# A change to a kernel

A Trainium2 kernel in Tile for eight cores. Each change is traced through the code before it is run; then its result is given, and at the end why.

## The inputs

From the reference program:

~~~python
kernel_name = 'mk_seq_postln_d1_jaxref_r8_f17f9a'
~~~

The reference program's inputs, by name, type and shape, before any split over the cores:

~~~text
L0_attn_x: bfloat16 [1, 1024, 512]
L0_attn_wq: bfloat16 [512, 4096]
L0_attn_wk: bfloat16 [512, 1024]
L0_attn_wv: bfloat16 [512, 1024]
L0_attn_wo: bfloat16 [4096, 512]
L0_ffn_ln_w: bfloat16 [512]
L0_ffn_gate_w: bfloat16 [1792, 512]
L0_ffn_up_w: bfloat16 [1792, 512]
L0_ffn_down_w: bfloat16 [512, 1792]
~~~

## The kernel

This version passes the check below.

~~~python
import numpy as np
import ml_dtypes
import concourse.bass as bass
from concourse import mybir
BF = mybir.dt.bfloat16
F32 = mybir.dt.float32
ALU = mybir.AluOpType
ACTF = mybir.ActivationFunctionType
ET = mybir.EngineType
T, HID, HD, NH = 1024, 512, 128, 4
GROUPS = [list(range(8))]
IT = 112
RMS_EPS = 1e-5
LN_EPS = 1e-5
SCALE = float(1.0 / np.sqrt(HD))
RL_LO, RL_HI = float(np.exp(-60.0)), float(np.exp(40.0))
T0 = (5, 0)
NT = (3, 5)
M = (48, 80)
def input_shard_spec():
    c = ("core_a", "core_b", "hbm")
    return {
        "L0_attn_wq": (None, c),
        "L0_attn_wk": (None, c),
        "L0_attn_wv": (None, c),
        "L0_attn_wo": (c, None),
        "L0_ffn_gate_w": (c, None),
        "L0_ffn_up_w": (c, None),
        "L0_ffn_down_w": (None, c),
    }
def _rope_tables():
    THETA, FACTOR, HI_FF, LO_FF, ORIG_MAX = (500000.0, 8.0, 4.0, 1.0, 1024)
    inv = 1.0 / THETA ** (np.arange(0, HD, 2, dtype=np.float64) / HD)
    wavelen = 2.0 * np.pi / inv
    low_wl = ORIG_MAX / LO_FF
    high_wl = ORIG_MAX / HI_FF
    smooth = (ORIG_MAX / wavelen - LO_FF) / (HI_FF - LO_FF)
    scaled = np.where(wavelen > low_wl, inv / FACTOR, inv)
    mid = (wavelen <= low_wl) & (wavelen >= high_wl)
    scaled = np.where(mid, (1 - smooth) * inv / FACTOR + smooth * inv, scaled)
    inv = scaled.astype(np.float32)
    pos = np.arange(T, dtype=np.float32)
    fr = pos[:, None] * inv[None, :]
    emb = np.concatenate([fr, fr], axis=-1)
    return np.cos(emb).T.copy(), np.sin(emb).T.copy()
def _sel():
    sel = np.zeros((128, 5, 80), np.float32)
    for p in range(128):
        for t in range(5):
            sel[p, t, 16 * t + p % 16] = 1.0
    return sel.reshape(128, 400).astype(ml_dtypes.bfloat16)
def kernel(tc, ins, outs):
    nc = tc.nc
    out = outs[0]
    x = ins["L0_attn_x"]
    cos_np, sin_np = _rope_tables()
    sin_np[64:128] *= -1.0
    tab = nc.inline_tensor(
        np.concatenate([cos_np, sin_np], axis=1).astype(ml_dtypes.bfloat16), name="ropetab"
    )
    cst = nc.inline_tensor(_sel(), name="constmats")
    with (
        tc.sbuf_pool(name="w", bufs=1) as wp,
        tc.sbuf_pool(name="pt", bufs=4) as pp,
        tc.sbuf_pool(name="tmp", bufs=2) as tp,
        tc.psum_pool(name="ps_s", bufs=2) as ps_s,
        tc.psum_pool(name="ps_o", bufs=2) as ps_o,
        tc.psum_pool(name="ps_m", bufs=2) as ps_m,
    ):
        warm = wp.tile([128, 512], BF, name="warm")
        nc.vector.memset(warm[:], 0.0)
        warm2 = wp.tile([128, 1], BF, name="warm2")
        ident_t = wp.tile([128, 128], BF, name="ident")
        ident = ident_t[:]
        mask_t = wp.tile([128, 128], BF, name="mask")
        mask = mask_t[:]
        sel = wp.tile([128, 5, 80], BF, name="sel")
        x_sb = wp.tile([128, 8, HID], BF, name="x_sb")
        wq = wp.tile([128, 4, 512], BF, name="wq")
        wk = wp.tile([128, 4, 128], BF, name="wk")
        wv = wp.tile([128, 4, 128], BF, name="wv")
        wo = wp.tile([128, 4, 512], BF, name="wo")
        tabs = wp.tile([128, 2, T], BF, name="tabs")
        gw = wp.tile([IT, 2, HID], BF, name="gw")
        uw = wp.tile([IT, 2, HID], BF, name="uw")
        dw = wp.tile([128, 4, 2 * IT], BF, name="dw")
        lnw = wp.tile([128, 4], BF, name="lnw")
        xres = [wp.tile([M[c], HID], BF, name=f"xres{c}") for c in range(2)]
        nc.gpsimd.memset(ident, 1.0)
        nc.gpsimd.affine_select(
            ident, ident, pattern=[[1, 128]], compare_op=ALU.is_equal, fill=0.0, base=0, channel_multiplier=-1
        )
        nc.gpsimd.memset(mask, 1.0)
        nc.gpsimd.affine_select(
            mask, mask, pattern=[[1, 128]], compare_op=ALU.is_ge, fill=0.0, base=0, channel_multiplier=-1
        )
        slab = wp.tile([128, 2816], BF, name="slab")
        wall = wp.tile([128, 8, 2816], BF, name="wall")
        pieces = (((0, 1), (2,)), ((0, 1, 2, 3, 4),))
        send = [[wp.tile([128, len(p), HID], BF, name=f"send{c}{i}") for i, p in enumerate(pieces[c])] for c in (0, 1)]
        recv = [[wp.tile([128, len(p), HID], BF, name=f"recv{c}{i}") for i, p in enumerate(pieces[c])] for c in (0, 1)]
        RW = (HID, HID + 16)
        res = [wp.tile([M[c], RW[c]], BF, name=f"res{c}") for c in range(2)]
        gat = [wp.tile([M[c], 8, RW[c]], BF, name=f"gat{c}") for c in range(2)]
        rls = wp.tile([128, NH, 8], F32, name="rls")
        bad = wp.tile([128, 32], F32, name="bad")
        badc = wp.tile([128, 1], BF, name="badc")
        ones = wp.tile([128, 80], BF, name="ones")
        flag_f = wp.tile([1, 1], F32, name="flag_f")
        flag = wp.tile([1, 1], mybir.dt.int32, name="flag")
        nc.gpsimd.memset(ones[:], 1.0)
        nc.gpsimd.memset(res[1][:, HID:], 0.0)
        mhalf = wp.tile([80, 1], F32, name="mhalf")
        nc.gpsimd.memset(mhalf[:], -0.5)
        lnwc = wp.tile([128, 4], F32, name="lnwc")
        v1 = wp.tile([128, 8, 129], BF, name="v1")
        nc.gpsimd.memset(v1[:, :, 128:129], 1.0)
        nc.gpsimd.memset(slab[64:128, 1792:2816], 0.0)
        xT = wp.tile([128, 4, T], BF, name="xT")
        kq = wp.tile([128, 1 + NH, T], BF, name="kq")
        aT = [wp.tile([128, NH, 128 * NT[c]], BF, name=f"aT{c}") for c in range(2)]
        shared = [wall[:], gat[0][:], gat[1][:]] + [r[:] for rc in recv for r in rc]
        cx = {}
        with (
            tc.collective(replica_groups=GROUPS, shared_outs=shared, sems=6) as cc,
            tc.manual_schedule(engines={ET.PE, ET.SP, ET.Activation}),
        ):
            cx["cc"], cx["sems"] = cc, cc.sems
            xv = x[0].rearrange("(t p) h -> p t h", p=128)
            tabv = tab[:, :].rearrange("p (c t) -> p c t", c=2)
            def load_x(eng, t, n=1):
                eng.dma_start(out=x_sb[:, t : t + n, :], in_=xv[:, t : t + n, :])
            load_x(nc.sync, 0)
            load_x(nc.scalar, 1)
            load_x(nc.sync, 2)
            load_x(nc.scalar, 3)
            nc.sync.dma_start(out=wk[:], in_=ins["L0_attn_wk"].rearrange("(p k) n -> p k n", p=128))
            nc.scalar.dma_start(out=wq[:], in_=ins["L0_attn_wq"].rearrange("(p k) n -> p k n", p=128))
            nc.sync.dma_start(out=tabs[:, :, 0:512], in_=tabv[:, :, 0:512])
            load_x(nc.sync, 4, 2)
            load_x(nc.sync, 6, 2)
            nc.sync.dma_start(out=wv[:], in_=ins["L0_attn_wv"].rearrange("(p k) n -> p k n", p=128))
            nc.sync.dma_start(out=tabs[:, :, 512:1024], in_=tabv[:, :, 512:1024])
            def load_gu():
                nc.sync.dma_start(out=lnw[:], in_=ins["L0_ffn_ln_w"].rearrange("(k p) -> p k", p=128))
                nc.gpsimd.tensor_scalar_mul(lnwc[:], lnw[:], float((1.0 + RMS_EPS) ** -0.5))
                nc.sync.dma_start(out=gw[:], in_=ins["L0_ffn_gate_w"].rearrange("(k p) n -> p k n", p=IT))
                nc.sync.dma_start(out=uw[:], in_=ins["L0_ffn_up_w"].rearrange("(k p) n -> p k n", p=IT))
            def load_dw():
                nc.sync.dma_start(out=dw[:], in_=ins["L0_ffn_down_w"].rearrange("(k p) n -> p k n", p=128))
            def load_rest():
                nc.sync.dma_start(out=wo[:], in_=ins["L0_attn_wo"].rearrange("(k p) n -> p k n", p=128))
                nc.sync.dma_start(out=sel[:], in_=cst[:, :].rearrange("p (t m) -> p t m", t=5))
                pid = nc.sync.partition_id()
                xr = x[0].rearrange("(m r) h -> m r h", r=8)
                for c in (1, 0):
                    nc.sync.dma_start(
                        out=xres[c][:],
                        in_=xr[16 * T0[c] : 16 * T0[c] + M[c], bass.ds(pid, 1), :].rearrange("m r h -> m (r h)"),
                    )
            nc.scalar.activation(warm2[:], warm[:, 0:1], ACTF.Exp)
            pw = ps_m.tile([128, 512], F32, name="psm")
            for _ in range(5):
                nc.tensor.matmul(pw[:], warm[:, 0:128], warm[:], start=True, stop=True)
            st = {}
            def xtr(t):
                pool, name = ((ps_s, "pss"), (ps_m, "psm"), (ps_s, "pss"), (ps_o, "pso"))[t // 2]
                pt = pool.tile([128, 4, 128], BF, name=name)
                for k in range(4):
                    nc.tensor.transpose(pt[:, k, :], x_sb[:, t, k : HID : 4], ident)
                if t in (0, 2, 3):
                    nc.vector.tensor_copy(xT[:, :, bass.ts(t, 128)], pt[:])
                else:
                    nc.scalar.copy(xT[:, :, bass.ts(t, 128)], pt[:])
            def proj_rope(i, half, psum, pool_t1=False):
                pool, name = psum
                raw = tp.tile([128, 2, 512], BF, name="raw")
                t1 = tp.tile([128, 2, 512], BF, name="t1")
                t2 = tp.tile([128, 2, 512], BF, name="t2")
                for b in range(2):
                    ii, hf = (i + b, half) if half is not None else (i, b)
                    ps = pool.tile([128, 512], F32, name=name)
                    for k in range(4):
                        w = wk[:, k, :] if ii == 0 else wq[:, k, 128 * ii - 128 : 128 * ii]
                        nc.tensor.matmul(ps[:], w, xT[:, k, bass.ts(hf, 512)], start=k == 0, stop=k == 3)
                    cos, sin = (tabs[:, a, bass.ts(hf, 512)] for a in range(2))
                    nc.scalar.copy(raw[:, b], ps[:])
                    (nc.gpsimd if pool_t1 else nc.vector).tensor_mul(t1[:, b], raw[:, b], cos)
                    nc.vector.tensor_mul(t2[0:64, b], raw[64:128, b], sin[64:128])
                    nc.vector.tensor_mul(t2[64:128, b], raw[0:64, b], sin[0:64])
                    nc.vector.tensor_add(kq[:, ii, bass.ts(hf, 512)], t1[:, b], t2[:, b])
            def vproj(g):
                pv = ps_m.tile([128, 4, 128], F32, name="psm")
                for t in range(4):
                    for k in range(4):
                        nc.tensor.matmul(
                            pv[:, t, :], xT[:, k, bass.ts(4 * g + t, 128)], wv[:, k, :], start=k == 0, stop=k == 3
                        )
                nc.scalar.copy(v1[:, 4 * g : 4 * g + 4, 0:128], pv[:])
            def slab_gu(wi, wt):
                pt = ps_m.tile([128, 4, 2, IT], BF, name="psm")
                for k in range(4):
                    for i in range(2):
                        nc.tensor.transpose(pt[:, k, i, :], wt[:, i, bass.ts(k, 128)], ident[0:IT, 0:IT])
                nc.vector.tensor_copy(
                    slab[:, 896 * wi : 896 * wi + 896], pt[:].rearrange("p k a b -> p (k a b)")
                )
            def slab_d():
                pt = ps_s.tile([IT, 2, 512], BF, name="pss")
                for i in range(2):
                    for k in range(4):
                        nc.tensor.transpose(pt[:, i, bass.ts(k, 128)], dw[:, k, bass.ts(i, IT)], ident)
                nc.vector.tensor_copy(slab[0:IT, 1792:2816], pt[:].rearrange("p a b -> p (a b)"))
            def gather_w():
                cc, sems = cx["cc"], cx["sems"]
                inc = cc.remote_dma_broadcast_einops(
                    wall[:], slab[:], remote_sem=sems[0], repeat="R p c -> S p R c"
                )
                cc.wait_inc(sems[0], inc, acquire=[wall[:]])
            PLAN = {
                1: (
                    ([(0, 0, 0, 0, 4), (1, 0, 1, 1, 3)], (0, 4, 2)),
                    (
                        [(0, 0, 2, 2, 2), (0, 2, 3, 3, 1), (0, 3, 0, 4, 1)]
                        + [(1, 0, 4, 4, 1), (1, 1, 1, 4, 1), (1, 2, 2, 4, 1), (1, 3, 3, 4, 1)],
                        (0, 2, 3),
                    ),
                ),
                0: (
                    ([(0, 0, 0, 5, 3), (1, 0, 1, 5, 3)], None),
                    ([(0, 0, 2, 5, 3), (1, 0, 3, 5, 3)], None),
                    ([(0, 0, 4, 5, 3), (1, 0, 5, 5, 3)], (3, 1, 1)),
                    ([(0, 0, 6, 6, 2), (0, 2, 7, 7, 1)], (0, 2, 2)),
                ),
            }
            def s_group(c, h, g):
                if g == 0:
                    st[c, h] = dict(P=pp.tile([128, 2816], BF, name="P"), at={}, tot=0)
                d = st[c, h]
                blocks, diag = PLAN[c][g]
                ps = ps_s.tile([128, 2, 512], F32, name="pss")
                n0 = sum(b[4] for b in blocks if b[0] == 0)
                n1 = sum(b[4] for b in blocks if b[0] == 1)
                for bank, o, j, t, n in blocks:
                    nc.tensor.matmul(
                        ps[:, bank, 128 * o : 128 * (o + n)], kq[:, 0, bass.ts(j, 128)],
                        kq[:, 1 + h, 128 * t : 128 * (t + n)], start=True, stop=True,
                    )
                    for i in range(n):
                        d["at"][j, t + i] = d["tot"] + 128 * (n0 * bank + o + i)
                dst = d["P"][:, d["tot"] : d["tot"] + 128 * (n0 + n1)]
                if n0 == n1:
                    dst, src = dst.rearrange("p (b q) -> p b q", b=2), ps[:, :, 0 : 128 * n0]
                else:
                    src = ps[:].rearrange("p a b -> p (a b)")[:, 0 : 128 * (n0 + n1)]
                nc.scalar.activation(dst, src, ACTF.Exp, scale=SCALE)
                if diag:
                    o, step, n = diag
                    o = d["tot"] + 128 * o
                    blk = d["P"][:, o : o + 128 * step * n].rearrange("p (b q) -> p b q", b=n)[:, :, 0:128]
                    nc.vector.tensor_mul(blk, blk, mask.unsqueeze(1).to_broadcast([128, n, 128]))
                d["tot"] += 128 * (n0 + n1)
            def av(c, h, ts):
                d = st[c, h]
                if "an" not in d:
                    d["an"] = pp.tile([128, 5, 128], BF, name="an")
                n, t0 = len(ts), ts[0]
                po = ps_o.tile([128, 3, 129], F32, name="pso")
                for i, ti in enumerate(ts):
                    t = T0[c] + ti
                    for j in range(t + 1):
                        o = d["at"][j, t]
                        nc.tensor.matmul(po[:, i, :], d["P"][:, o : o + 128], v1[:, j, :], start=j == 0, stop=j == t)
                rl = rls[:, h, T0[c] + t0 : T0[c] + t0 + n]
                nc.vector.reciprocal(rl, po[:, 0:n, 128])
                nc.vector.tensor_mul(
                    d["an"][:, t0 : t0 + n, :], po[:, 0:n, 0:128], rl.unsqueeze(2).to_broadcast([128, n, 128])
                )
            def tr(c, h, ts, psum=(ps_m, "psm")):
                pt = psum[0].tile([128, 5, 128], BF, name=psum[1])
                n = len(ts)
                for i, t in enumerate(ts):
                    nc.tensor.transpose(pt[:, i, :], st[c, h]["an"][:, t, :], ident)
                nc.vector.tensor_copy(
                    aT[c][:, h, 128 * ts[0] : 128 * (ts[0] + n)], pt[:, 0:n, :].rearrange("p a b -> p (a b)")
                )
            def oproj(c, t):
                po = ps_m.tile([128, 512], F32, name="psm")
                for h in range(NH):
                    nc.tensor.matmul(
                        po[:], aT[c][:, h, bass.ts(t, 128)], wo[:, h, :], start=h == 0, stop=h == NH - 1
                    )
                i = [t in p for p in pieces[c]].index(True)
                dst = send[c][i][:, t - pieces[c][i][0], :]
                if c == 0 and t == 2:
                    nc.vector.tensor_copy(dst[:, 0:256], po[:, 0:256])
                    nc.scalar.copy(dst[:, 256:512], po[:, 256:512])
                elif t % 2 == 0:
                    nc.vector.tensor_copy(dst, po[:])
                else:
                    nc.scalar.copy(dst, po[:])
                if t == pieces[c][i][-1]:
                    cc, sem = cx["cc"], cx["sems"][1 + (2 if c == 1 else i)]
                    inc = cc.remote_dma_broadcast_einops(
                        recv[c][i][:].rearrange("p t h -> p (t h)"),
                        send[c][i][:].rearrange("p t h -> p (t h)"),
                        remote_sem=sem,
                        rearrange="R (a S) c -> S (R a) c",
                    )
                    cc.wait_inc(sem, inc, acquire=[recv[c][i][:]])
            def ln_stats(halves, m):
                s6 = tp.tile([80, 2, 6], F32, name="s6")
                for i in range(2):
                    nc.vector.bn_stats(s6[0:m, i], halves[i])
                mv = tp.tile([80, 2], F32, name="mv")
                nc.vector.bn_aggr(mv[0:m], s6[0:m])
                return mv
            def ln_scale(mv, m, rms, pool_nb=False):
                rs = tp.tile([80, 1], F32, name=f"rs{rms}")
                eps = LN_EPS * RMS_EPS / (1.0 + RMS_EPS) if rms else LN_EPS
                vv = tp.tile([80, 1], F32, name=f"vv{rms}")
                nc.vector.tensor_scalar_add(vv[0:m], mv[0:m, 1:2], eps)
                nc.gpsimd.tensor_tensor(rs[0:m], vv[0:m], mhalf[0:m], op=ALU.pow)
                nb = tp.tile([80, 1], F32, name=f"nb{rms}")
                if pool_nb:
                    nc.gpsimd.tensor_scalar(nb[0:m], rs[0:m], mv[0:m, 0:1], -1.0, op0=ALU.mult, op1=ALU.mult)
                else:
                    nc.vector.scalar_tensor_tensor(
                        nb[0:m], rs[0:m], -1.0, mv[0:m, 0:1], op0=ALU.mult, op1=ALU.mult
                    )
                return rs, nb
            def ln_apply(dst, halves, mv, rs, nb, m, both):
                for i in (1, 0):
                    d = dst[:, bass.ts(i, 256)]
                    if i == 0 and both:
                        nc.vector.tensor_scalar(
                            d, halves[0], mv[0:m, 0:1], rs[0:m], op0=ALU.subtract, op1=ALU.mult
                        )
                    else:
                        nc.scalar.activation(d, halves[i], ACTF.Identity, scale=rs[0:m], bias=nb[0:m])
            fs = [{}, {}]
            def ysum(c):
                m = M[c]
                if c == 1:
                    py_t = ps_m.tile([128, 2, 256], F32, name="psm")
                    halves = [py_t[0:m, i] for i in range(2)]
                else:
                    halves = []
                    for i in range(2):
                        py_t = ps_o.tile([128, 256], F32, name="pso")
                        halves.append(py_t[0:m, :])
                for i in range(2):
                    py, cs = halves[i], bass.ts(i, 256)
                    nc.tensor.matmul(py, ident[0:m, 0:m], xres[c][:, cs], start=True, stop=False)
                    for k, p in enumerate(pieces[c]):
                        for b, t in enumerate(p):
                            nc.tensor.matmul(
                                py, sel[:, t, 0:m], recv[c][k][:, b, cs], start=False, stop=t == NT[c] - 1
                            )
                mv = ln_stats(halves, m)
                fs[c].update(halves=halves, mv=mv, rms=ln_scale(mv, m, 1, c == 1), ln=ln_scale(mv, m, 0, c == 1))
            def apply(c, what):
                m, f = M[c], fs[c]
                t = tp.tile([80, HID], BF, name=what)
                rs, nb = f["rms" if what == "nx" else "ln"]
                ln_apply(t[0:m], f["halves"], f["mv"], rs, nb, m, c == 0 and what == "nx")
                f[what] = t
            def nxtr(c):
                m = M[c]
                pt = ps_s.tile([128, 4, 128], BF, name="pss")
                for k in range(4):
                    nc.tensor.transpose(pt[:, k, 0:m], fs[c]["nx"][0:m, bass.ts(k, 128)], ident[0:m, 0:m])
                nxT = tp.tile([128, 4, 80], BF, name="nxT")
                nc.vector.tensor_mul(
                    nxT[:, :, 0:m], pt[:, :, 0:m], lnwc[:].unsqueeze(2).to_broadcast([128, 4, m])
                )
                fs[c]["nxT"] = nxT
                fs[c]["hT"] = tp.tile([128, 16, 80], BF, name="hT")
            def gateup(c, q):
                m = M[c]
                nxT, hT = fs[c]["nxT"], fs[c]["hT"]
                if c == 1:
                    pg_t = ps_s.tile([128, 2, 512], F32, name="pss")
                    pg = pg_t[:, :, 0 : 4 * m]
                else:
                    pool, name = ((ps_s, "pss"), (ps_o, "pso"))[q // 2]
                    pg_t = pool.tile([128, 2, 192], F32, name=name)
                    pg = pg_t[:]
                for i in range(4):
                    r, ii = (4 * q + i) // 2, i % 2
                    for w in range(2):
                        for k in range(4):
                            o = 896 * w + k * 224 + ii * IT
                            nc.tensor.matmul(
                                pg[:, w, i * m : i * m + m], wall[:, r, o : o + 128], nxT[:, k, 0:m],
                                start=k == 0, stop=k == 3,
                            )
                g, u = pg[0:IT, 0, :], pg[0:IT, 1, :]
                th = tp.tile([IT, 320], F32, name="th")
                nc.scalar.activation(th[:, 0 : 4 * m], g, ACTF.Silu)
                nc.vector.tensor_mul(
                    hT[0:IT, 4 * q : 4 * q + 4, 0:m],
                    th[:, 0 : 4 * m].rearrange("p (a b) -> p a b", a=4),
                    u.rearrange("p (a b) -> p a b", a=4),
                )
            def down(c, q):
                m = M[c]
                if q == 0:
                    pool, name = ((ps_s, "pss"), (ps_m, "psm"))[c]
                    fs[c]["pd"] = pool.tile([128, 4, 128], F32, name=name)
                pd = fs[c]["pd"]
                for i in range(4 * q, 4 * q + 4):
                    for hc in range(4):
                        o = 1792 + 512 * (i % 2) + 128 * hc
                        nc.tensor.matmul(
                            pd[:, hc, 0:m], wall[0:IT, i // 2, o : o + 128], fs[c]["hT"][0:IT, i, 0:m],
                            start=i == 0 and hc == 0, stop=i == 15 and hc == 3, skip_group_check=True,
                        )
                if q == 3:
                    yT = tp.tile([128, 4, 80], BF, name="yT")
                    nc.vector.tensor_copy(yT[:, :, 0:m], pd[:, :, 0:m])
                    fs[c]["yT"] = yT
            def back(c):
                m = M[c]
                pool, name = ((ps_o, "pso"), (ps_m, "psm"))[c]
                halves = []
                for i in range(2):
                    pf_t = pool.tile([128, 256], F32, name=name)
                    pf = pf_t[0:m, :]
                    halves.append(pf)
                    nc.tensor.matmul(
                        pf, ident[0:m, 0:m], fs[c]["z"][0:m, bass.ts(i, 256)], start=True, stop=False,
                        skip_group_check=True,
                    )
                for i in range(2):
                    for b in range(2):
                        nc.tensor.matmul(
                            halves[i][:, bass.ts(b, 128)], fs[c]["yT"][:, 2 * i + b, 0:m], ident, start=False,
                            stop=b == 1, skip_group_check=True,
                        )
                mv = ln_stats(halves, m)
                ln_apply(res[c][:, 0:HID], halves, mv, *ln_scale(mv, m, 0), m, True)
                cc, sem = cx["cc"], cx["sems"][4 + c]
                inc = cc.remote_dma_broadcast_einops(gat[c][:], res[c][:], remote_sem=sem, repeat="R p c -> S p R c")
                cc.wait_inc(sem, inc, acquire=[gat[c][:]])
                ov = out[0].rearrange("(m r) h -> m r h", r=8)
                nc.sync.dma_start(out=ov[16 * T0[c] : 16 * T0[c] + m], in_=gat[c][:, :, 0:HID])
            def count_bad():
                r = rls[:].rearrange("p a b -> p (a b)")
                nc.vector.tensor_scalar(bad[:], r, RL_LO, None, op0=ALU.is_ge)
                nc.vector.scalar_tensor_tensor(bad[:], r, RL_HI, bad[:], op0=ALU.is_le, op1=ALU.mult)
                nc.vector.tensor_scalar(bad[:], bad[:], -1.0, 1.0, op0=ALU.mult, op1=ALU.add)
                with nc.allow_low_precision("a count: only whether it is zero matters"):
                    nc.vector.tensor_reduce(badc[:], bad[:], op=ALU.add, axis=mybir.AxisListType.X)
                pb = ps_m.tile([80, 1], F32, name="psm")
                nc.tensor.matmul(pb[:], ones[:], badc[:], start=True, stop=True)
                nc.vector.tensor_copy(res[1][:, HID : HID + 1], pb[:])
            def any_bad():
                nc.vector.tensor_reduce(
                    flag_f[:], gat[1][0:1, :, HID : HID + 1], op=ALU.add, axis=mybir.AxisListType.XY
                )
                nc.vector.tensor_scalar(flag_f[:], flag_f[:], 0.5, None, op0=ALU.is_ge)
                nc.vector.tensor_copy(flag[:], flag_f[:])
            def safe_attention(c, h):
                for ti in range(NT[c]):
                    t = T0[c] + ti
                    w = 128 * (t + 1)
                    ps = ps_s.tile([128, 2, 512], F32, name="pss")
                    for b in range((w + 511) // 512):
                        n = min(512, w - 512 * b)
                        nc.tensor.matmul(
                            ps[:, b, 0:n], kq[:, 1 + h, bass.ts(t, 128)], kq[:, 0, 512 * b : 512 * b + n],
                            start=True, stop=True,
                        )
                    sc = tp.tile([128, T], F32, name="sc", bufs=1)
                    nc.scalar.copy(sc[:, 0:w], ps[:].rearrange("p a b -> p (a b)")[:, 0:w])
                    nc.gpsimd.affine_select(
                        sc[:, 128 * t : w], sc[:, 128 * t : w], pattern=[[-1, 128]], compare_op=ALU.is_ge,
                        fill=-3e38, base=0, channel_multiplier=1,
                    )
                    mx = tp.tile([128, 1], F32, name="mx")
                    nc.vector.tensor_reduce(mx[:], sc[:, 0:w], op=ALU.max, axis=mybir.AxisListType.X)
                    nc.vector.tensor_scalar_mul(mx[:], mx[:], -SCALE)
                    P = pp.tile([128, 2816], BF, name="P")
                    l = tp.tile([128, 1], F32, name="l")
                    nc.scalar.activation(
                        P[:, 0:w], sc[:, 0:w], ACTF.Exp, scale=SCALE, bias=mx[:], accum_out=l[:]
                    )
                    nc.vector.reciprocal(l[:], l[:])
                    nc.vector.tensor_scalar_mul(P[:, 0:w], P[:, 0:w], l[:])
                    pt = ps_m.tile([128, T], BF, name="psm")
                    for j in range(t + 1):
                        nc.tensor.transpose(pt[:, bass.ts(j, 128)], P[:, bass.ts(j, 128)], ident)
                    nc.vector.tensor_copy(P[:, 1024 : 1024 + w], pt[:, 0:w])
                    po = ps_o.tile([128, 128], F32, name="pso")
                    for j in range(t + 1):
                        nc.tensor.matmul(
                            po[:], v1[:, j, 0:128], P[:, 1024 + 128 * j : 1152 + 128 * j], start=j == 0, stop=j == t
                        )
                    nc.scalar.copy(aT[c][:, h, bass.ts(ti, 128)], po[:])
            for t in range(4):
                xtr(t)
            O, Mm, S = (ps_o, "pso"), (ps_m, "psm"), (ps_s, "pss")
            proj_rope(0, 0, O)
            proj_rope(2, 0, Mm)
            load_gu()
            load_dw()
            for t in range(4, 8):
                xtr(t)
            vproj(0)
            slab_gu(0, gw)
            s_group(1, 0, 0)
            slab_gu(1, uw)
            load_rest()
            proj_rope(0, 1, O, True)
            slab_d()
            gather_w()
            s_group(1, 1, 0)
            proj_rope(2, 1, Mm, True)
            s_group(1, 2, 0)
            proj_rope(4, None, O, True)
            vproj(1)
            s_group(1, 0, 1)
            av(1, 0, (0, 1))
            s_group(1, 3, 0)
            av(1, 1, (0, 1))
            s_group(1, 1, 1)
            av(1, 2, (0, 1))
            av(1, 0, (2, 3, 4))
            s_group(1, 2, 1)
            av(1, 3, (0, 1))
            av(1, 1, (2, 3, 4))
            tr(1, 0, range(5))
            s_group(1, 3, 1)
            av(1, 2, (2, 3, 4))
            tr(1, 1, range(5))
            s_group(0, 0, 0)
            av(1, 3, (2, 3, 4))
            tr(1, 2, range(5))
            s_group(0, 0, 1)
            s_group(0, 0, 2)
            tr(1, 3, range(5))
            oproj(1, 0)
            s_group(0, 0, 3)
            oproj(1, 1)
            for h in range(NH - 1):
                for g in range(4):
                    s_group(0, h + 1, g)
                    if h == 0 and g < 3:
                        oproj(1, g + 2)
                    if g == 1:
                        if h > 0:
                            tr(0, h - 1, range(3))
                        av(0, h, (0, 1))
                    if h == 2 and g == 0:
                        ysum(1)
                    if g == 3:
                        av(0, h, (2,))
            apply(1, "nx")
            nc.scalar.activation(warm2[:], st[0, 3]["P"][:, 2687:2688], ACTF.Silu)
            apply(1, "z")
            av(0, 3, (0, 1))
            tr(0, 2, range(3))
            av(0, 3, (2,))
            tr(0, 3, (0, 1), S)
            nxtr(1)
            tr(0, 3, (2,), S)
            oproj(0, 0)
            oproj(0, 1)
            oproj(0, 2)
            gateup(1, 0)
            count_bad()
            gateup(1, 1)
            gateup(1, 2)
            ysum(0)
            gateup(1, 3)
            apply(0, "nx")
            apply(0, "z")
            for q in range(4):
                down(1, q)
            nxtr(0)
            back(1)
            gateup(0, 0)
            gateup(0, 1)
            gateup(0, 2)
            gateup(0, 3)
            for q in range(4):
                down(0, q)
            back(0)
            any_bad()
        redo = nc.values_load(flag[:], min_val=0, max_val=1)
        with tc.If(redo != 0):
            with tc.collective(replica_groups=GROUPS, shared_outs=shared[1:], sems=5) as cc:
                cx["cc"], cx["sems"] = cc, [None] + list(cc.sems)
                for c in (1, 0):
                    for h in range(NH):
                        safe_attention(c, h)
                    for t in range(NT[c]):
                        oproj(c, t)
                for c in (1, 0):
                    ysum(c)
                    apply(c, "nx")
                    apply(c, "z")
                    nxtr(c)
                    for q in range(4):
                        gateup(c, q)
                    for q in range(4):
                        down(c, q)
                    back(c)
~~~

## The check

Each version is built for the chip and then run in the instruction-level simulator with its race detector on. The run must end, and the outputs must be finite and agree with the reference within bounds. A version can fail by a data race, a semaphore race, a deadlock, NaN or inf, wrong values, a read of memory that it has not written, or a refusal by the build. The simulator fills memory that was never written with NaN and refuses most reads of bytes that still belong to an earlier tile. Tile gives a tile its slot at its first write; tiles of one tag take their slots in the order in which the code first writes them, while other ready work may be reordered; a deadlock over slots is found when the kernel is built.

## Change 1, to the kernel above

~~~diff
--- before.py
+++ after.py
@@ -94,8 +94,10 @@
         nc.gpsimd.affine_select(
             mask, mask, pattern=[[1, 128]], compare_op=ALU.is_ge, fill=0.0, base=0, channel_multiplier=-1
         )
-        slab = wp.tile([128, 2816], BF, name="slab")
-        wall = wp.tile([128, 8, 2816], BF, name="wall")
+        slab = wp.tile([128, 1792], BF, name="slab")
+        wall = wp.tile([128, 8, 1792], BF, name="wall")
+        dslab = wp.tile([IT, 1024], BF, name="dslab")
+        dwall = wp.tile([128, 7, 1024], BF, name="dwall")
         pieces = (((0, 1), (2,)), ((0, 1, 2, 3, 4),))
         send = [[wp.tile([128, len(p), HID], BF, name=f"send{c}{i}") for i, p in enumerate(pieces[c])] for c in (0, 1)]
         recv = [[wp.tile([128, len(p), HID], BF, name=f"recv{c}{i}") for i, p in enumerate(pieces[c])] for c in (0, 1)]
@@ -115,11 +117,10 @@
         lnwc = wp.tile([128, 4], F32, name="lnwc")
         v1 = wp.tile([128, 8, 129], BF, name="v1")
         nc.gpsimd.memset(v1[:, :, 128:129], 1.0)
-        nc.gpsimd.memset(slab[64:128, 1792:2816], 0.0)
         xT = wp.tile([128, 4, T], BF, name="xT")
         kq = wp.tile([128, 1 + NH, T], BF, name="kq")
         aT = [wp.tile([128, NH, 128 * NT[c]], BF, name=f"aT{c}") for c in range(2)]
-        shared = [wall[:], gat[0][:], gat[1][:]] + [r[:] for rc in recv for r in rc]
+        shared = [wall[:], dwall[:], gat[0][:], gat[1][:]] + [r[:] for rc in recv for r in rc]
         cx = {}
         with (
             tc.collective(replica_groups=GROUPS, shared_outs=shared, sems=6) as cc,
@@ -210,13 +211,17 @@
                 for i in range(2):
                     for k in range(4):
                         nc.tensor.transpose(pt[:, i, bass.ts(k, 128)], dw[:, k, bass.ts(i, IT)], ident)
-                nc.vector.tensor_copy(slab[0:IT, 1792:2816], pt[:].rearrange("p a b -> p (a b)"))
+                nc.vector.tensor_copy(dslab[:], pt[:].rearrange("p a b -> p (a b)"))
             def gather_w():
                 cc, sems = cx["cc"], cx["sems"]
                 inc = cc.remote_dma_broadcast_einops(
                     wall[:], slab[:], remote_sem=sems[0], repeat="R p c -> S p R c"
                 )
-                cc.wait_inc(sems[0], inc, acquire=[wall[:]])
+                inc += cc.remote_dma_broadcast_einops(
+                    dwall[:], dslab[:].rearrange("(n i) c -> n i c", i=16), remote_sem=sems[0],
+                    repeat="R n i c -> S (R i) n c",
+                )
+                cc.wait_inc(sems[0], inc, acquire=[wall[:], dwall[:]])
             PLAN = {
                 1: (
                     ([(0, 0, 0, 0, 4), (1, 0, 1, 1, 3)], (0, 4, 2)),
@@ -375,33 +380,31 @@
                     nxT[:, :, 0:m], pt[:, :, 0:m], lnwc[:].unsqueeze(2).to_broadcast([128, 4, m])
                 )
                 fs[c]["nxT"] = nxT
-                fs[c]["hT"] = tp.tile([128, 16, 80], BF, name="hT")
+                fs[c]["hT"] = tp.tile([128, 14, 80], BF, name="hT")
             def gateup(c, q):
                 m = M[c]
+                n = min(4, 14 - 4 * q)
                 nxT, hT = fs[c]["nxT"], fs[c]["hT"]
                 if c == 1:
                     pg_t = ps_s.tile([128, 2, 512], F32, name="pss")
-                    pg = pg_t[:, :, 0 : 4 * m]
                 else:
                     pool, name = ((ps_s, "pss"), (ps_o, "pso"))[q // 2]
                     pg_t = pool.tile([128, 2, 192], F32, name=name)
-                    pg = pg_t[:]
-                for i in range(4):
-                    r, ii = (4 * q + i) // 2, i % 2
+                for i in range(n):
                     for w in range(2):
                         for k in range(4):
-                            o = 896 * w + k * 224 + ii * IT
+                            o = 896 * w + 224 * k + 16 * (4 * q + i)
                             nc.tensor.matmul(
-                                pg[:, w, i * m : i * m + m], wall[:, r, o : o + 128], nxT[:, k, 0:m],
+                                pg_t[:, w, i * m : i * m + m], wall[:, :, o : o + 16], nxT[:, k, 0:m],
                                 start=k == 0, stop=k == 3,
                             )
-                g, u = pg[0:IT, 0, :], pg[0:IT, 1, :]
-                th = tp.tile([IT, 320], F32, name="th")
-                nc.scalar.activation(th[:, 0 : 4 * m], g, ACTF.Silu)
+                g, u = pg_t[:, 0, 0 : n * m], pg_t[:, 1, 0 : n * m]
+                th = tp.tile([128, 320], F32, name="th")
+                nc.scalar.activation(th[:, 0 : n * m], g, ACTF.Silu)
                 nc.vector.tensor_mul(
-                    hT[0:IT, 4 * q : 4 * q + 4, 0:m],
-                    th[:, 0 : 4 * m].rearrange("p (a b) -> p a b", a=4),
-                    u.rearrange("p (a b) -> p a b", a=4),
+                    hT[:, 4 * q : 4 * q + n, 0:m],
+                    th[:, 0 : n * m].rearrange("p (a b) -> p a b", a=n),
+                    u.rearrange("p (a b) -> p a b", a=n),
                 )
             def down(c, q):
                 m = M[c]
@@ -409,12 +412,12 @@
                     pool, name = ((ps_s, "pss"), (ps_m, "psm"))[c]
                     fs[c]["pd"] = pool.tile([128, 4, 128], F32, name=name)
                 pd = fs[c]["pd"]
-                for i in range(4 * q, 4 * q + 4):
+                for i in range(4 * q, min(4 * q + 4, 14)):
                     for hc in range(4):
-                        o = 1792 + 512 * (i % 2) + 128 * hc
+                        o = 512 * (i // 7) + 128 * hc
                         nc.tensor.matmul(
-                            pd[:, hc, 0:m], wall[0:IT, i // 2, o : o + 128], fs[c]["hT"][0:IT, i, 0:m],
-                            start=i == 0 and hc == 0, stop=i == 15 and hc == 3, skip_group_check=True,
+                            pd[:, hc, 0:m], dwall[:, i % 7, o : o + 128], fs[c]["hT"][:, i, 0:m],
+                            start=i == 0 and hc == 0, stop=i == 13 and hc == 3, skip_group_check=True,
                         )
                 if q == 3:
                     yT = tp.tile([128, 4, 80], BF, name="yT")
@@ -590,7 +593,7 @@
             any_bad()
         redo = nc.values_load(flag[:], min_val=0, max_val=1)
         with tc.If(redo != 0):
-            with tc.collective(replica_groups=GROUPS, shared_outs=shared[1:], sems=5) as cc:
+            with tc.collective(replica_groups=GROUPS, shared_outs=shared[2:], sems=5) as cc:
                 cx["cc"], cx["sems"] = cc, [None] + list(cc.sems)
                 for c in (1, 0):
                     for h in range(NH):
~~~

### Trace

1. Hunks in order.
 - `slab` shrinks to [128, 1792] and `wall` to [128, 8, 1792]. New are `dslab` [112, 1024] and `dwall` [128, 7, 1024].
 - The memset of `slab[64:128, 1792:2816]` goes, and `shared` gains `dwall[:]` at index 1.
 - `slab_d` copies into `dslab`.
 - `gather_w` makes two broadcasts on `sems[0]` and one wait.
 - `hT` becomes [128, 14, 80].
 - `gateup` takes `n` chunks of 128 outputs, with stationary `wall[:, :, o : o + 16]`.
 - `down` runs 14 chunks of K=128 from `dwall`.
 - The redo collective takes `shared[2:]`.

2. Space. `slab` plus `wall` took 5632 + 45056 = 50688 bytes per partition. The four tiles now take 3584 + 28672 + 2048 + 14336 = 48640, and `hT` shrinks too. Space gets easier.

3. Is every byte of `slab` written before the send, with the memset gone? `slab_gu(0, gw)` writes 0:896 and `slab_gu(1, uw)` writes 896:1792, on 128 partitions each. The memset covered only columns that no longer exist. `dslab[:]` is written whole from `pt` [112, 2, 512], which is 1024 columns. Both copies precede `gather_w()` in the code, so nothing unwritten is sent.

4. Index map for gate and up. In `slab`, the column is 896·w + 224·k + 112·ii + j, with j below 112. A core's own intermediate index is 112·ii + j, from 0 to 223.
 - Chunk 0 takes columns 0..15 of each of eight ranks, so output partition 16·r + c is rank r, index c.
 - Chunk 6 starts at 96 and ends at 111. Chunk 7 starts at 112, which is ii=1, j=0, so no chunk straddles the halves.
 - Chunk 13 with w=1, k=3 has o = 896 + 672 + 208 = 1776, and 1776 + 16 = 1792, the end of the row.

5. Is `wall[:, :, o : o + 16]` a legal stationary operand? Partition is dim 0. The later dims are 8 steps of 1792 elements and 16 of 1, all inside the tile's row and below the 16-bit step limit. It has 128 columns. The Trainium skill's SBUF page allows later dims as element steps along the partition, and these stay there.

6. PSUM in `gateup`.
 - For c=1, m=80, four chunks fill 320 columns of each bank of [128, 2, 512].
 - For c=0, m=48, they fill 192 of 192, and both `w` halves share one 1536-byte region of a bank.
 - Each k group runs start to stop before the next opens, so a later start clears bits of finished sums only.
 - At q=3, n = min(4, 2) = 2. Columns 0:160 or 0:96 are written, and exactly `0 : n * m` is read.
 - The multiply has `th` in SBUF and `u` in PSUM, a single PSUM input.
 - `th` and `hT` now span the 128 partitions that the matmul writes.

7. `down`. The trips are i = 0..3, 4..7, 8..11 and 12..13. Start falls at i=0, hc=0; the other hc columns find cleared bits and overwrite. Stop falls at i=13, hc=3, and q=3 still makes `yT`. For i=8, `dwall[:, 1, 512 + 128*hc : ...]` must hold, on partition 16·r + c, rank r's half 1, j = 16 + c. `hT` chunk 8 holds index 128 + c = 112 + 16 + c. The contraction agrees, provided that `dwall` is filled as `(R i) n c`.

8. Semaphore. Two broadcasts raise `sems[0]`, and `inc +=` sums both before one `wait_inc` that acquires both tiles. The Trainium skill's DMA page warns about a shared semaphore when the wait is for only part of the total. Here the full sum means that both have landed. No earlier threshold is waited on, so this closes.

9. The redo. `shared[2:]` drops `wall` and `dwall` and keeps `gat` and `recv`, and sems=5 still matches `[None] + list(cc.sems)`. The weights are only read there.

10. Is the second broadcast's source addressable? Its lines are `dslab[:].rearrange("(n i) c -> n i c", i=16)` and `repeat="R n i c -> S (R i) n c"`.
 - `dslab` has 112 partitions, so n=7 steps 16 partitions and i=16 steps 1 partition.
 - The destination for sender R is partitions 16R..16R+15, each with 7·1024 elements along its row.
 - Matched to the destination, the source reads i (one partition), n (16 partitions), c. In its own order, n leads and i steps whole partitions. Either way a non-leading dim steps partitions.

11. Do older transfers have this form? `slab[:]` is `p c`, with one partition dim. `send` under `R (a S) c -> S (R a) c` gives each S sixteen partitions at step 8, again one partition dim. So the passing code gives no cover for two partition dims in one SBUF source.

12. What follows from it. The Trainium skill's DMA page names an SBUF view such as `(k p) f -> p k f` as mis-addressed: partition comes from dim 0 only, and later steps run on inside that partition's row. The exception printed there is for a destination walked through a shape register, while this is a source. With i leading, n=1 would step 16·1024 elements, 32 KiB past the start of a 2 KiB row, into other tiles. The body of `remote_dma_broadcast_einops` is not printed, so whether it splits n into seven transfers cannot be seen. If it does, each piece is 16 partitions by 1024 columns, legal, and step 7 holds. If not, a builder check refuses the pattern or foreign bytes are read.

13. Weighing. Indices, PSUM groups, the semaphore sum and space all close. The one open place is the two-level partition source of `dslab`, which a page names as illegal addressing and which no earlier line exercises. A refusal by the build would be met before any read of foreign bytes. The forecast is a refusal at that operand, with a pass nearly as likely if the helper cuts the transfer along n.

Verdict before the run: the build refuses it (chance of passing: 50 in 100).

### Result

The version was refused by the build.

~~~text
AssertionError: an SBUF operand that walks partition rows in a dim other than its first is built with AP.rearrange_multi_partition, not passed as a plain AP: AP(tensor=Tile(name='dslab_136', shape=VecI64([128, 1024]), dtype=dt.bfloat16, base_partition=0, manual_sbuf_range=None, manual_base_name=None, donated_from=None), offset=0, ap=[[16384, 7], [1024, 16], [1, 1024]], const_val=None, runtime_checks=(), dep_tracking_offset=None)
~~~

## Trying a fix

Steps 10 and 12 found this fault. The refused source is `dslab`: `[16384, 7]` is n, sixteen rows of 1024 apart, and `[1024, 16]` is i, a second dim that walks partition rows. The repair builds this view with the named `AP.rearrange_multi_partition`; no other printed send has the form.

~~~diff
--- before.py
+++ after.py
@@ -219,5 +219,5 @@
                 )
                 inc += cc.remote_dma_broadcast_einops(
-                    dwall[:], dslab[:].rearrange("(n i) c -> n i c", i=16), remote_sem=sems[0],
+                    dwall[:], dslab[:].rearrange_multi_partition("(n i) c -> n i c", i=16), remote_sem=sems[0],
                     repeat="R n i c -> S (R i) n c",
                 )
~~~

The builder named by the message marks the split rows as partition steps, so the broadcast can place row 16·n + i on partition 16·R + i, slot n. Byte counts, columns, the summed increment and the acquire stay as traced. The risk is the call's form, which is not printed, and whether the helper permutes such a view with its `(R i) n c` pattern. A pass is likelier than a second refusal. Chance of passing: 74 in 100.

The patched version was refused by the build.

~~~text
AssertionError: matmul: the stationary operand (lhsT) lowers to [[14336, 128], [1792, 8], [1, 16]], which must be a [K, M] pattern with exactly one free dimension (got 3 dims including the partition dim); slice or rearrange lhsT so its free dims merge (the compiler back end: "RHS AP can only have one free dimension")
~~~

### A second try, on top of the first

The first fault is gone: the new builder's view was accepted, and a fault behind it now shows. In `gateup` the stationary `wall[:, :, o : o + 16]` is 8 runs of 16 columns, 1792 apart. Runs 1792 apart cannot merge, so `[1792, 8], [1, 16]` are two free dims where one is allowed; step 5 tested only partitions and row bounds. The change set this off by mixing eight ranks in one chunk. A repair that keeps this operand stationary must give all 128 columns one step. Since 1792 = 16·112 and w, k and chunk number 2·4·14 = 112 cases, storing column i of case m at 112·i + m in `slab` puts rank r's column at 112·(16·r + i) + m: step 112, count 128. Only the `slab_gu` copy and the `gateup` operand change; the `wall` transfer stays. `down` already has one free dim.

~~~diff
--- before.py
+++ after.py
@@ -205,5 +205,6 @@
                         nc.tensor.transpose(pt[:, k, i, :], wt[:, i, bass.ts(k, 128)], ident[0:IT, 0:IT])
                 nc.vector.tensor_copy(
-                    slab[:, 896 * wi : 896 * wi + 896], pt[:].rearrange("p k a b -> p (k a b)")
+                    slab[:].rearrange("p (i m) -> p m i", i=16)[:, 56 * wi : 56 * wi + 56, :],
+                    pt[:].rearrange("p k a (n i) -> p (k a n) i", i=16),
                 )
             def slab_d():
@@ -394,7 +395,8 @@
                     for w in range(2):
                         for k in range(4):
-                            o = 896 * w + 224 * k + 16 * (4 * q + i)
+                            o = 56 * w + 14 * k + 4 * q + i
                             nc.tensor.matmul(
-                                pg_t[:, w, i * m : i * m + m], wall[:, :, o : o + 16], nxT[:, k, 0:m],
+                                pg_t[:, w, i * m : i * m + m],
+                                wall[:].rearrange("p r c -> p (r c)")[:, o : 14336 : 112], nxT[:, k, 0:m],
                                 start=k == 0, stop=k == 3,
                             )
~~~

Each stationary becomes `[14336, 128], [112, 128]`, one free dim; the largest start is 56 + 42 + 13 = 111, so the count is always 128. The two copies fill all 1792 columns, 56 of every 112 each. Output partition 16·r + i still holds rank r, index 16·chunk + i, which matches `dwall`. No tile grows. The remaining risk is the unseen lowering and detector handling of the multi-partition send; it weighs less than the closed arithmetic. Chance of passing: 82 in 100.

The patched version passed the check.

The pass confirms both mends together: the declared `dslab` view and the step-112 stationary. The column reorder, run only in that last try, cures the second refusal for the check and keeps every part of the change; it gives up only contiguous columns. "Step 5 tested only partitions and row bounds" is too narrow: it also tested the 16-bit step limit and counted 128 columns. No other printed place needs mending, and the patched version was not run on a chip.

## Why change 1 failed

Two rules decide the case, and both come from the messages. An SBUF operand that walks partitions in a dim other than its first, here the source of the remote broadcast, must be built with `AP.rearrange_multi_partition`. Step 12 gives the likely ground: in a plain view the partition comes from dim 0 only. Outside `perf_mode=DoubleRow`, a matmul's stationary operand must also lower to a partition dim and exactly one free dim, so legal steps inside the row are not enough.

Before the change neither rule was broken. `slab[:]` and the `send` views walked partitions in one dim, and `wall[:, r, o : o + 128]` was one contiguous run. Declaring the view cures the first fault for the check; giving the gathered columns one step cures the second.

On a chip. The build refuses this version, so no program exists and nothing reaches a chip.

The trace in hindsight. The forecast named the first refusal rightly, and steps 10 and 12 decided it. Step 12 left open whether the helper splits n; the runs show that the plain view is refused and the declared one passes, but not how it is split. Step 5 is where the trace went wrong: it called `wall[:, :, o : o + 16]` legal after testing partitions, row bounds, step size and column count, without counting free dims. Step 13 therefore called the `dslab` source "the one open place" while a second fault stood behind it. The index maps of steps 4 and 7 hold for which rank and index each output partition carries; the patched version keeps that map and moves only the columns of `slab`.

To carry over. When a change feeds an SBUF view to a remote DMA or a matmul, write out its step and count list. For the DMA, if a dim after the first steps one or more whole rows of the tile, check that the view is built with `rearrange_multi_partition` and not plain `rearrange`. For a stationary operand, check that all free dims merge into one step.
